# A change to a kernel

A Trainium2 kernel in raw Bass. Each change is traced through the code before it is run; then its result is given, and at the end why.

## The reference

~~~python
import numpy as np
import jax
import jax.numpy as jnp
def _softmax(x, axis=-1):
    return jax.nn.softmax(x, axis=axis)
def _gelu(x):
    return jax.nn.gelu(x, approximate=True)
def _silu(x):
    return jax.nn.silu(x)
def _sigmoid(x):
    return jax.nn.sigmoid(x)
def _layernorm(x, axis=-1, eps=1e-05):
    m = jnp.mean(x, axis=axis, keepdims=True)
    v = jnp.var(x, axis=axis, keepdims=True)
    return (x - m) / jnp.sqrt(v + eps)
def _scatter_add(tgt, idx, src, axis=0):
    return tgt.at[idx].add(src)
def _segment_sum(src, seg, n):
    return jax.ops.segment_sum(src, seg, n)
kernel_name = 'mk_recurrent_d1_jaxref_r8_1856e0'
def setup_inputs(seed: int=0):
    np.random.seed(seed)
    _w = jnp.asarray
    def _L0_attn_setup():
        import math
        import jax, jax.numpy as jnp
        import numpy as np
        N_HEADS = 32
        ALIBI_BIAS_MAX = 8
        def _alibi_slopes(n_heads, alibi_bias_max=8):
            _n = 2 ** math.ceil(math.log2(n_heads))
            m = jnp.arange(1, _n + 1, dtype=jnp.float32) * (alibi_bias_max / _n)
            slopes = 1.0 / jnp.power(2.0, m)
            if _n != n_heads:
                slopes = jnp.concatenate([slopes[1::2], slopes[::2]])[:n_heads]
            return slopes
        key = jax.random.key(seed)
        k1, k2, k3 = jax.random.split(key, 3)
        B, S, D = (1, 256, 512)
        x = jax.random.normal(k1, (B, S, D), dtype=jnp.float32)
        w_qkv = jax.random.normal(k2, (3 * D, D), dtype=jnp.float32) * 0.02
        b_qkv = jnp.zeros((3 * D,), dtype=jnp.float32)
        w_out = jax.random.normal(k3, (D, D), dtype=jnp.float32) * 0.02
        b_out = jnp.zeros((D,), dtype=jnp.float32)
        return {'x': x, 'w_qkv': w_qkv, 'b_qkv': b_qkv, 'w_out': w_out, 'b_out': b_out}
    _L0_attn_in = _L0_attn_setup()
    def _L0_ffn_setup():
        import jax, jax.numpy as jnp
        import numpy as np
        _TRIPLES = [(1, 2, 3), (1, 4, 5), (1, 7, 6), (2, 4, 6), (2, 5, 7), (3, 4, 7), (3, 6, 5)]
        def _oct_struct():
            S = np.zeros((8, 8, 8), np.float32)
            S[0, 0, 0] = 1.0
            for i in range(1, 8):
                S[0, i, i] = 1.0
                S[i, 0, i] = 1.0
                S[i, i, 0] = -1.0
            for a, b, c in _TRIPLES:
                for x, y, z in ((a, b, c), (b, c, a), (c, a, b)):
                    S[x, y, z] = 1.0
                    S[y, x, z] = -1.0
            return jnp.asarray(S)
        S_OCT = _oct_struct()
        N_EMBD = 512
        HIDDEN = 1366
        def ternary_dequant(W):
            scale = jnp.mean(jnp.abs(W))
            Wq = scale * jnp.clip(jnp.round(W / scale), -1.0, 1.0)
            return W + jax.lax.stop_gradient(Wq - W)
        def oct_ternary_linear(xp, W):
            Wq = ternary_dequant(W)
            M = jnp.einsum('jik,jod->koid', S_OCT, Wq)
            return jnp.einsum('...id,koid->...ko', xp, M)
        key = jax.random.key(seed)
        k1, k2, k3, k4 = jax.random.split(key, 4)
        B, T = (2, 256)
        d8, h8 = (N_EMBD // 8, HIDDEN // 8)
        std_in = 1.0 / np.sqrt(N_EMBD)
        std_h = 1.0 / np.sqrt(HIDDEN)
        return {'x': jax.random.normal(k1, (B, T, N_EMBD), jnp.float32), 'w_gate': jax.random.normal(k2, (8, h8, d8), jnp.float32) * std_in, 'w_up': jax.random.normal(k3, (8, h8, d8), jnp.float32) * std_in, 'w_down': jax.random.normal(k4, (8, d8, h8), jnp.float32) * std_h}
    _L0_ffn_in = _L0_ffn_setup()
    _d = {'L0_attn_x': _L0_attn_in['x'], 'L0_attn_w_qkv': _L0_attn_in['w_qkv'], 'L0_attn_b_qkv': _L0_attn_in['b_qkv'], 'L0_attn_w_out': _L0_attn_in['w_out'], 'L0_attn_b_out': _L0_attn_in['b_out'], 'L0_ffn_w_gate': _L0_ffn_in['w_gate'], 'L0_ffn_w_up': _L0_ffn_in['w_up'], 'L0_ffn_w_down': _L0_ffn_in['w_down']}
    _x0 = _d['L0_attn_x']
    _d['L0_attn_x'] = jax.random.normal(jax.random.fold_in(jax.random.key(seed), 1), (2, 1024, 512), dtype=_x0.dtype)
    del _x0
    return _d
def reference(L0_attn_x, L0_attn_w_qkv, L0_attn_b_qkv, L0_attn_w_out, L0_attn_b_out, L0_ffn_w_gate, L0_ffn_w_up, L0_ffn_w_down):
    def _L0_attn_ref(x, w_qkv, b_qkv, w_out, b_out):
        import math
        import jax, jax.numpy as jnp
        import numpy as np
        N_HEADS = 32
        ALIBI_BIAS_MAX = 8
        def _alibi_slopes(n_heads, alibi_bias_max=8):
            _n = 2 ** math.ceil(math.log2(n_heads))
            m = jnp.arange(1, _n + 1, dtype=jnp.float32) * (alibi_bias_max / _n)
            slopes = 1.0 / jnp.power(2.0, m)
            if _n != n_heads:
                slopes = jnp.concatenate([slopes[1::2], slopes[::2]])[:n_heads]
            return slopes
        B, S, D = x.shape
        H = N_HEADS
        hd = D // H
        qkv = jnp.einsum('bsd,od->bso', x, w_qkv) + b_qkv
        q, k, v = jnp.split(qkv, 3, axis=-1)
        q = q.reshape(B, S, H, hd)
        k = k.reshape(B, S, H, hd)
        v = v.reshape(B, S, H, hd)
        scale = 1.0 / math.sqrt(hd)
        scores = jnp.einsum('bqhd,bkhd->bhqk', q, k) * scale
        slopes = _alibi_slopes(H, ALIBI_BIAS_MAX)
        positions = jnp.arange(1 - S, 1, dtype=jnp.float32)
        alibi = slopes[:, None] * positions[None, :]
        scores = scores + alibi[None, :, None, :]
        causal = jnp.arange(S)[:, None] >= jnp.arange(S)[None, :]
        scores = jnp.where(causal[None, None, :, :], scores, jnp.float32(-1000000000.0))
        attn = jax.nn.softmax(scores, axis=-1)
        out = jnp.einsum('bhqk,bkhd->bqhd', attn, v).reshape(B, S, D)
        return jnp.einsum('bsd,od->bso', out, w_out) + b_out
    def _L0_ffn_ref(x, w_gate, w_up, w_down):
        import jax, jax.numpy as jnp
        import numpy as np
        _TRIPLES = [(1, 2, 3), (1, 4, 5), (1, 7, 6), (2, 4, 6), (2, 5, 7), (3, 4, 7), (3, 6, 5)]
        def _oct_struct():
            S = np.zeros((8, 8, 8), np.float32)
            S[0, 0, 0] = 1.0
            for i in range(1, 8):
                S[0, i, i] = 1.0
                S[i, 0, i] = 1.0
                S[i, i, 0] = -1.0
            for a, b, c in _TRIPLES:
                for x, y, z in ((a, b, c), (b, c, a), (c, a, b)):
                    S[x, y, z] = 1.0
                    S[y, x, z] = -1.0
            return jnp.asarray(S)
        S_OCT = _oct_struct()
        N_EMBD = 512
        HIDDEN = 1366
        def ternary_dequant(W):
            scale = jnp.mean(jnp.abs(W))
            Wq = scale * jnp.clip(jnp.round(W / scale), -1.0, 1.0)
            return W + jax.lax.stop_gradient(Wq - W)
        def oct_ternary_linear(xp, W):
            Wq = ternary_dequant(W)
            M = jnp.einsum('jik,jod->koid', S_OCT, Wq)
            return jnp.einsum('...id,koid->...ko', xp, M)
        B, T, D = x.shape
        xp = x.reshape(B, T, 8, D // 8)
        gate = oct_ternary_linear(xp, w_gate).reshape(B, T, -1)
        up = oct_ternary_linear(xp, w_up).reshape(B, T, -1)
        h = jax.nn.silu(gate) * up
        hp = h.reshape(B, T, 8, h.shape[-1] // 8)
        out = oct_ternary_linear(hp, w_down).reshape(B, T, D)
        return out
    x = L0_attn_x
    xn = _layernorm(x, axis=-1)
    s = _L0_attn_ref(xn, L0_attn_w_qkv, L0_attn_b_qkv, L0_attn_w_out, L0_attn_b_out)
    g = _silu(_L0_ffn_ref(xn, L0_ffn_w_gate, L0_ffn_w_up, L0_ffn_w_down))
    x = x + s * g
    return x
_drawn_inputs = setup_inputs
def setup_inputs(seed=0):
    import zlib
    import numpy as np
    out = dict(_drawn_inputs(seed))
    spreads = {'L0_attn_b_qkv': (0.0, 0.8), 'L0_attn_b_out': (0.0, 0.8)}
    factors = {'L0_attn_w_qkv': 8.0,
     'L0_attn_w_out': 8.0,
     'L0_ffn_w_gate': 5.778,
     'L0_ffn_w_up': 5.581,
     'L0_ffn_w_down': 5.571}
    for name, (base, spread) in spreads.items():
        noise = np.random.default_rng([zlib.crc32(name.encode()), seed]).standard_normal(out[name].shape)
        drawn = base * np.exp(spread * noise) if base else spread * noise
        out[name] = jnp.asarray(drawn.astype(out[name].dtype))
    for name, factor in factors.items():
        out[name] = (out[name] * factor).astype(out[name].dtype)
    return out
~~~

## The kernel

This version passes the check below. Parts that the changes do not touch are left out, as marked.

~~~python
import concourse.bass as bass
from concourse import mybir
from contextlib import ExitStack
B, S, D, H = 2, 1024, 512, 32
HD = D // H
T = B * S
P = 128
KT = D // P
CH = 512
NCH = T // CH
TT = CH // P
OC = 8
HO, DO = 1366 // OC, D // OC
HID = OC * HO
HT = -(-HID // P)
GRP = HO // 2
EPS = 1e-5
TRIPLES = [(1, 2, 3), (1, 4, 5), (1, 7, 6), (2, 4, 6), (2, 5, 7), (3, 4, 7), (3, 6, 5)]
QH = 4
NQ = H // QH
QUADS = B * NQ
KB = S // P
TERM_Q = [0, 0, 1, 1, 0, 2]
TERM_K = [0, 1, 0, 1, 2, 0]
ROWS_QK = HD * len(TERM_Q)
ROWS_MAX = ROWS_QK + 3
ROWS_ALL = ROWS_MAX + 3
SLOTS = 3
# ... lines 29 to 32 left out
def octonion():
    by = [[None] * OC for _ in range(OC)]
# ... lines 35 to 45 left out
QK0, V0, GU0, DN0 = 0, 2 * KT, 2 * KT + TT, 2 * KT + TT + 2 * HT
TILES = DN0 + TT
LAST = NCH - 1
LN_AT = [1, 2, 3, 6, 7]
LN_STEPS = 4 + 4 + 1 + 4 + 4
NSIG = 3
def hidden_rows(t):
    return min(P, HID - t * P)
def max_tiles():
    out = []
    for half in range(2):
        for qb in range(4 * half, KB):
            keys = min(CH, P * (qb + 1) - CH * half)
            n = CH // keys
# ... lines 60 to 91 stand in the diff
    q_scr = nc.dram_tensor("q_scr", [B, 3, D, S], bf16, kind="Internal").ap()
    k_scr = nc.dram_tensor("k_scr", [B, 3, D, S], bf16, kind="Internal").ap()
    v_scr = nc.dram_tensor("v_scr", [T, D], f32, kind="Internal").ap()
    g_scr = nc.dram_tensor("g_scr", [T, D], f32, kind="Internal").ap()
    o_scr = nc.dram_tensor("o_scr", [B, 2, NQ, P, CH], f32, kind="Internal").ap()
    r_scr = nc.dram_tensor("r_scr", [B, 2, NQ, QH, CH], f32, kind="Internal").ap()
    xf = x.rearrange("b s d -> (b s) d")
    outf = out.rearrange("b s d -> (b s) d")
    top = ExitStack()
    with top:
        def alloc(stack, name, shape, dt):
            return stack.enter_context(nc.sbuf_tensor(name, shape, dt))
        def sem(name):
            return top.enter_context(nc.semaphore(name))
        psum = top.enter_context(nc.psum_tensor("psum", [P, 8, CH], f32))
        banks = [psum[:, i, :] for i in range(8)]
        identf = alloc(top, "identf", [P, P], f32)
        identb = alloc(top, "identb", [P, P], bf16)
        causal = alloc(top, "causal", [P, P], bf16)
        ones = alloc(top, "ones", [P, P], f32)
        primer = alloc(top, "primer", [P, 16], f32)
        OH = alloc(top, "OH", [P, KT, D], f32r)
        OL = alloc(top, "OL", [P, KT, D], f32r)
        ffn = ExitStack()
# ... lines 116 to 123 stand in the diff
        NG, ND = 2 * 2 * OC * DO, OC * HO
        GN = shared[0:GRP, 0:NG].rearrange("p (w g j d) -> p w g j d", w=2, g=2, j=OC)
        DN = shared[:, NG:NG + ND].rearrange("p (j d) -> p j d", j=OC)
        gtern = shared[0:GRP, NG + ND:NG + ND + NG // 2].bitcast(bf16).rearrange("p (w g j d) -> p w g j d", w=2, g=2, j=OC)
        dtern = shared[:, NG + ND + NG // 2:NG + ND + NG // 2 + ND // 2].bitcast(bf16).rearrange("p (j d) -> p j d", j=OC)
        hid = [alloc(ffn, f"hid{i}", [P, CH], f32) for i in range(NSIG)]
        g_stage = [alloc(ffn, f"g_stage{i}", [P, D], f32) for i in range(2)]
        sig_scale = alloc(ffn, "sig_scale", [P, 1], f32)
        ffn_scale = alloc(ffn, "ffn_scale", [P, 1], f32)
        s_const = sem("s_const")
# ... lines 134 to 167 left out
        def evacuated(c, p):
            return c * TILES + TILES + p + 1
        def pe_gated(pe, c, bank, free, beside):
            for t in range(HT):
                for w in range(2):
                    p, n = GU0 + 2 * t + w, hidden_rows(t)
                    free(c, p)
                    for kt in range(KT):
                        wt = MG[:, kt, w, t * P:t * P + n]
                        nc.tensor.matmul(bank(p)[0:n], wt, X16H[:, kt, :], start=(kt == 0), stop=False)
                        last = nc.tensor.matmul(bank(p)[0:n], wt, X16L[:, kt, :], start=False, stop=(kt == KT - 1))
                    last.then_inc(tile_done, 1)
                    beside(p)
            for t in range(TT):
                p, tok = DN0 + t, slice(t * P, (t + 1) * P)
                free(c, p)
                for k in range(HT):
                    n = hidden_rows(k)
                    if t == 0:
                        pe.wait_ge(hl_done, c * HT + k + 1)
                    nc.tensor.matmul(bank(p), HHs[0:n, k, tok], MD[0:n, k, :], start=(k == 0), stop=False)
                    last = nc.tensor.matmul(bank(p), HLs[0:n, k, tok], MD[0:n, k, :], start=False, stop=(k == HT - 1))
                last.then_inc(tile_done, 1)
                beside(p)
        def act_gated(act, c, bank, beside):
            def high(t):
                n = hidden_rows(t)
                act.wait_ge(evac_done, evacuated(c, GU0 + 2 * t + 1))
                nc.scalar.activation(HHs[0:n, t, :], hid[t % NSIG][0:n], ACT.Identity).then_inc(hh_done, 1)
            for t in range(HT):
                p, n = GU0 + 2 * t, hidden_rows(t)
                act.wait_ge(tile_done, c * TILES + p + 1)
                if t >= NSIG:
                    act.wait_ge(hl_done, c * HT + t - NSIG + 1)
                nc.scalar.activation(hid[t % NSIG][0:n], bank(p)[0:n], ACT.Sigmoid, scale=sig_scale[0:n, 0:1]).then_inc(sig_done, 1)
# ... lines 203 to 206 left out
            for t in range(TT):
                p = DN0 + t
                act.wait_ge(tile_done, c * TILES + p + 1)
                if t >= NSIG:
                    act.wait_ge(evac_done, evacuated(c, p - NSIG))
                nc.scalar.activation(hid[(HT + t) % NSIG][:], bank(p), ACT.Sigmoid, scale=ffn_scale[:, 0:1]).then_inc(sig_done, 1)
                beside(p)
        def dve_gated(dve, c, bank, beside):
            for t in range(HT):
                p, n, h = GU0 + 2 * t, hidden_rows(t), hid[t % NSIG]
                dve.wait_ge(sig_done, c * (HT + TT) + t + 1)
                nc.vector.tensor_tensor(h[0:n], bank(p)[0:n], h[0:n], ALU.mult).then_inc(evac_done, 1)
                beside(p)
                dve.wait_ge(tile_done, c * TILES + p + 2)
# ... lines 221 to 224 left out
            for t in range(TT):
                dve.wait_ge(sig_done, c * (HT + TT) + HT + t + 1)
# ... lines 227 to 235 left out
        def sp_gated(sp, c):
            for t in range(TT):
                sp.wait_ge(evac_done, evacuated(c, DN0 + t))
                sp.dma_start(g_scr[bass.ds(c * CH + t * P, P), :], g_stage[t % 2][:]).then_inc(g_stored[t % 2], 16)
        one = ExitStack()
        with one:
            WH = alloc(one, "WH", [P, KT, 3 * D], f32r)
            WL = alloc(one, "WL", [P, KT, 3 * D], f32r)
            XH = alloc(one, "XH", [P, KT, CH], f32r)
            XL = alloc(one, "XL", [P, KT, CH], f32r)
# ... lines 246 to 272 left out
            RING = 6
            def bank_of(p):
                return banks[2 + p % RING]
            def emptied(c, p):
                if p >= RING:
                    return evacuated(c, p - RING)
                before = max(b for b in range(TILES) if b % RING == p % RING)
# ... lines 280 to 460 left out
            def _(dve):
# ... lines 462 to 529 left out
                for k in range(OC):
                    for i in range(OC):
                        j, sign = OCT[k][i]
                        rows = slice(DO * (i % 2), DO * (i % 2 + 1))
                        last = nc.vector.tensor_scalar(MG[rows, i // 2, :, k * HO:(k + 1) * HO], TTs[rows, :, j, :], sign, None, ALU.mult)
                    last.then_inc(mg_done, 1)
# ... lines 536 to 541 left out
            def _(pe):
                def free(c, p):
                    pe.wait_ge(evac_done, emptied(c, p))
                def qk(c):
                    pe.wait_ge(xl_done, c * 2 * KT + 2 * KT)
                    for m in range(2 * KT):
                        cols = slice(m * P, (m + 1) * P)
                        free(c, QK0 + m)
                        for kt in range(KT):
                            nc.tensor.matmul(bank_of(QK0 + m), WH[:, kt, cols], XH[:, kt, :], start=(kt == 0), stop=False)
                            nc.tensor.matmul(bank_of(QK0 + m), WH[:, kt, cols], XL[:, kt, :], start=False, stop=False)
                            last = nc.tensor.matmul(bank_of(QK0 + m), WL[:, kt, cols], XH[:, kt, :], start=False, stop=(kt == KT - 1))
                        last.then_inc(tile_done, 1)
                def v(c):
                    for t in range(TT):
                        tok, cols = slice(t * P, (t + 1) * P), slice(2 * D, 3 * D)
                        free(c, V0 + t)
                        for kt in range(KT):
                            nc.tensor.matmul(bank_of(V0 + t), XH[:, kt, tok], WH[:, kt, cols], start=(kt == 0), stop=False)
                            nc.tensor.matmul(bank_of(V0 + t), XH[:, kt, tok], WL[:, kt, cols], start=False, stop=False)
                            last = nc.tensor.matmul(bank_of(V0 + t), XL[:, kt, tok], WH[:, kt, cols], start=False, stop=(kt == KT - 1))
                        last.then_inc(tile_done, 1)
# ... lines 564 to 575 left out
                for n in range(NWT):
                    og, kt, _, _ = weight(n)
# ... lines 578 to 581 left out
                    for t in range(TT):
                        last = nc.tensor.transpose(banks[2 + n % RING][:, t * P:(t + 1) * P], wslot[og % 2][:, t, kt * P:(kt + 1) * P], identf[:])
                    last.then_inc(wt_done, 1)
                pe.wait_ge(asum_done, 3)
                pe.wait_ge(xl_done, 2 * KT)
                nc.tensor.matmul(banks[0][:, 0:3], ones[:], asum[:], start=True, stop=True).then_inc(mean_ready, 1)
# ... lines 588 to 590 left out
                for n in range(NTT):
# ... lines 592 to 594 left out
                    dst = banks[n % 2].bitcast(bf16)
                    for jj in range(OC // 2):
                        for g in range(2):
                            at = (jj * 2 + g) * (GRP + 1)
                            for r in range(2):
                                last = nc.tensor.transpose(dst[DO * r:DO * (r + 1), at:at + GRP],
                                                           gtern[:, w, g, jq * (OC // 2) + jj, :], identb[0:GRP, 0:GRP])
                    last.then_inc(tt_done, 1)
# ... lines 603 to 605 left out
                def transpose_down(m):
                    if m >= 2:
                        pe.wait_ge(md_done, m - 1)
                    dst = banks[m % 2].bitcast(bf16)
                    for k in range(OC // 2):
                        last = nc.tensor.transpose(dst[0:hidden_rows(m), k * P:(k + 1) * P],
                                                   mdn[:, k, m * P:m * P + hidden_rows(m)], identb[:])
                    last.then_inc(mdt_done, 1)
                def beside(p):
                    if GU0 <= p < DN0:
                        t, up = divmod(p - GU0, 2)
                        if not up:
                            transpose_down(t)
                            if t + 1 < HT:
                                pe.wait_ge(mg_done, k_of(t + 1) + 1)
                        elif t == HT - 1:
                            pe.wait_ge(md_done, HT)
# ... lines 623 to 625 left out
                pe_gated(pe, 0, bank_of, free, beside)
                with pe.Fori(1, LAST) as c:
                    qk(c)
                    v(c)
                    pe_gated(pe, c, bank_of, free, beside_of(c))
                qk(LAST)
                v(LAST)
        two = ExitStack()
        with two:
# ... lines 635 to 674 stand in the diff
            @block.sync
# ... lines 676 to 693 stand in the diff
                    sp.dma_start(o_scr[bass.ds(t // NQ, 1), c, bass.ds(t % NQ, 1)].rearrange("a b p t -> p (a b) t"), osum[c][:]
                                 ).then_inc(o_stored[c], 16)
# ... lines 696 to 768 stand in the diff
                                                   op1=ALU.subtract).then_inc(max_step, 1)
                    dve.wait_ge(max_step, t * MSTEP + 3)
# ... lines 771 to 856 stand in the diff
                        step(g * SLOTS + s + 1, (s + 1) % SLOTS, True, True)
# ... lines 858 to 863 stand in the diff
            bo_row = alloc(three, "bo_row", [P, D], f32)
            den = alloc(three, "den", [P, CH], f32)
            rec = [alloc(three, f"rec{i}", [P, KT, CH], f32) for i in range(2)]
            num = [alloc(three, f"num{i}", [P, KT, CH], f32) for i in range(2)]
            AH = [alloc(three, f"AH{i}", [P, KT, CH], f32r) for i in range(2)]
            AL = [alloc(three, f"AL{i}", [P, KT, CH], f32r) for i in range(2)]
            gate = [alloc(three, f"gate{i}", [P, TT, D], f32) for i in range(2)]
            xres = [alloc(three, f"xres{i}", [P, TT, D], f32) for i in range(2)]
            scaled = [alloc(three, f"scaled{i}", [P, D], f32) for i in range(2)]
# ... lines 873 to 890 left out
            def _(sp):
                sp.dma_start(den[:], o_scr.rearrange("b c q (h x d) t -> x d (b c q) h t", x=2, d=HD)[1, 0]).then_inc(den_loaded, 16)
# ... lines 893 to 896 left out
                with sp.Fori(0, NCH // 2) as g:
                    for i in range(2):
                        sp.wait_ge(al_done, g * (2 * KT) + i * KT + KT)
                        for kt in range(KT):
                            for u in range(2):
                                rows = slice(QH * HD * u, QH * HD * (u + 1))
                                src = o_scr[bass.ds(g, 1), i, 2 * kt + u].rearrange("a (h x d) t -> x (a h) d t", x=2, d=HD)
                                sp.dma_start(num[i][rows, kt], src[0]).then_inc(sums_loaded[i], 16)
                                src = r_scr[bass.ds(g, 1), i, 2 * kt + u].rearrange("a h t -> (a h) t").unsqueeze(1)
                                sp.dma_start(rec[i][rows, kt], src.to_broadcast([QH, HD, CH])).then_inc(sums_loaded[i], 16)
                        sp.wait_ge(fin_done, g * (2 * TT) + i * TT + TT)
                        for dst, src in ((gate, g_scr), (xres, xf)):
# ... lines 909 to 911 left out
            def _(pool):
                for n, (ring, count) in enumerate(((al_done, 2 * KT), (fin_done, 2 * TT), (proj_read, 2 * TT), (proj_done, 2 * TT))):
                    nc.gpsimd.memset(primer[:, n:n + 1], 0.0).then_inc(ring, count)
                with pool.Fori(0, NCH // 2) as g:
                    for i in range(2):
                        for t in range(TT):
                            n = g * (2 * TT) + i * TT + t
                            pool.wait_ge(gated_done, n + 1)
                            nc.gpsimd.tensor_tensor(fin[:, bass.ds(n, 1), :].rearrange("p a d -> p (a d)"), scaled[t % 2][:], xres[i][:, t, :], ALU.add).then_inc(fin_done, 1)
                            pool.wait_ge(fin_done, n + 1 + 2 * TT)
                            pool.dma_start(outf[bass.ds(g * (2 * CH) + i * CH + t * P, P), :], fin[:, bass.ds(n, 1), :].rearrange("p a d -> p (a d)")).then_inc(fin_stored, 16)
                pool.wait_ge(fin_stored, NCH * TT * 16)
            @block.vector
            def _(dve):
# ... lines 926 to 933 left out
                def finish(c):
                    i = c % 2
                    dve.wait_ge(tok_loaded[i], (c // 2 + 1) * TOK_LOADS * 16)
                    for t in range(TT):
                        n = c * TT + t
                        dve.wait_ge(proj_done, n + 1 + 2 * TT)
                        if n >= 2:
                            dve.wait_ge(fin_done, n - 1 + 2 * TT)
                        nc.vector.tensor_tensor(scaled[t % 2][:], banks[TT * i + t], bo_row[:], ALU.add).then_inc(proj_read, 1)
                        dve.wait_ge(proj_read, n + 1 + 2 * TT)
                        nc.vector.tensor_tensor(scaled[t % 2][:], scaled[t % 2][:], gate[i][:, t, :], ALU.mult).then_inc(gated_done, 1)
# ... lines 945 to 953 left out
            def _(act):
# ... lines 955 to 961 left out
            def _(pe):
                with pe.Fori(0, NCH // 2) as g:
                    for i in range(2):
                        pe.wait_ge(al_done, g * (2 * KT) + i * KT + KT + 2 * KT)
                        for t in range(TT):
                            tok = slice(t * P, (t + 1) * P)
                            pe.wait_ge(proj_read, g * (2 * TT) + i * TT + t + 1)
                            for kt in range(KT):
                                nc.tensor.matmul(banks[TT * i + t], AH[i][:, kt, tok], OH[:, kt, :], start=(kt == 0), stop=False)
                                nc.tensor.matmul(banks[TT * i + t], AH[i][:, kt, tok], OL[:, kt, :], start=False, stop=False)
                                last = nc.tensor.matmul(banks[TT * i + t], AL[i][:, kt, tok], OH[:, kt, :], start=False, stop=(kt == KT - 1))
                            last.then_inc(proj_done, 1)
def alibi_parts():
# ... lines 975 to 978 left out
    parts = []
    for _ in range(3):
# ... lines 981 to 983 left out
    return np.ascontiguousarray(np.stack(parts, axis=1))
# ... lines 985 to 998 left out
~~~

## The check

Each version is built for the chip and then run in the instruction-level simulator with its race detector on. The run must end, and the outputs must be finite and agree with the reference within bounds. A version can fail by a data race, a semaphore race, a deadlock, NaN or inf, wrong values, a read of memory that it has not written, or a refusal by the build. The simulator fills memory that was never written with NaN and refuses most reads of bytes that still belong to an earlier tile.

## Change 1, to the kernel above

~~~diff
--- before.py
+++ after.py
@@ -60,32 +60,51 @@
             for h in range(0, QH, n):
                 out.append((qb, h, min(n, QH - h), CH * half, keys))
     return out
+MRING = 3
 MAXT = max_tiles()
 NMAX = len(MAXT)
-STEPS = [(c, kb) for c in range(S // CH) for kb in range(4 * (c + 1))]
+NITEM = NMAX + 1
+ROWS_AT = 2
+def steps():
+    out = []
+    for c in range(S // CH):
+        out += [(c, [(kb, 0, CH)]) for kb in range(4 * c + 1)]
+        out += [(c, [(4 * c + 2, 0, CH - 2 * P)]), (c, [(4 * c + 1, 0, CH - P), (4 * c + 3, CH - P, P)])]
+    return out
+STEPS = steps()
 NST = len(STEPS)
-COLS = [CH - P * max(0, kb - 4 * c) for c, kb in STEPS]
-DIAG = [kb >= 4 * c for c, kb in STEPS]
-LEAD = 10
-LAG = 2
-PSLOTS = 4
-def interleave(ahead, lead):
+COLS = [sum(w for _, _, w in blocks) for _, blocks in STEPS]
+DIAG = [n for n, (c, blocks) in enumerate(STEPS) if blocks[0][0] >= 4 * c]
+ENDS = [max(n for n, st in enumerate(STEPS) if st[0] == c) for c in range(S // CH)]
+LEAD = 11
+LAG = 3
+PSLOTS = 5
+def position(u, i):
+    if isinstance(u, int) and u == 0:
+        at = i - (i > ROWS_AT)
+        return at, at % MRING
+    if isinstance(u, int) and u == QUADS:
+        return QUADS * NITEM - 1, (QUADS * NITEM - 1) % MRING
+    return u * NITEM - 1 + i, (i - 1) % MRING
+def interleave(first, ahead, lead):
     main = []
-    for n in range(NST + LAG):
-        if n < NST:
-            main += [("scores", n, pair, 2 * COLS[n] + 2 * P * DIAG[n]) for pair in range(2)]
+    for n in range(NST):
+        main += [("scores", 0, (n, pair), 2 * COLS[n]) for pair in range(2)]
         if n >= LAG:
-            main.append(("products", n - LAG, 0, 4 * COLS[n - LAG]))
-    tiles = ([(1, j) for j in range(LEAD, NMAX)] if ahead else []) + ([(2, j) for j in range(LEAD)] if lead else [])
-    cost = [MAXT[j][2] * MAXT[j][4] + 64 for _, j in tiles]
+            main.append(("products", 0, n - LAG, 4 * COLS[n - LAG]))
+        elif not first:
+            main.append(("products", -1, NST + n - LAG, 4 * COLS[NST + n - LAG]))
+    items = [(1, i) for i in range(LEAD, NITEM)] if ahead else []
+    items += [(2, i) for i in (range(LEAD) if lead else [ROWS_AT])] if ahead else []
+    cost = [P if i == ROWS_AT else MAXT[i - (i > ROWS_AT)][2] * MAXT[i - (i > ROWS_AT)][4] + 64 for _, i in items]
     whole, done, out, spent = sum(m[3] for m in main), 0, [], 0
     for m in main:
         out.append(m[:3])
         done += m[3]
-        while tiles and (spent + cost[0] / 2) * whole <= done * (sum(cost) + spent):
+        while items and (spent + cost[0] / 2) * whole <= done * (sum(cost) + spent):
             spent += cost.pop(0)
-            out.append(("maximum", *tiles.pop(0)))
-    return out + [("maximum", *x) for x in tiles]
+            out.append(("maximum", *items.pop(0)))
+    return out + [("maximum", *x) for x in items]
 def program(nc, x, w_qkv, b_qkv, w_out, b_out, w_gate, w_up, w_down, alibi, out):
     f32, f32r, bf16, f16 = mybir.dt.float32, mybir.dt.float32r, mybir.dt.bfloat16, mybir.dt.float16
     ALU, ACT, AX = mybir.AluOpType, mybir.ActivationFunctionType, mybir.AxisListType
@@ -116,8 +135,8 @@
         top.enter_context(ffn)
         MG = alloc(ffn, "MG", [P, KT, 2, HID], f16)
         MD = alloc(ffn, "MD", [P, HT, D], f16)
-        X16H = alloc(ffn, "X16H", [P, KT, CH], f16)
-        X16L = alloc(ffn, "X16L", [P, KT, CH], f16)
+        X16 = alloc(ffn, "X16", [P, 2, KT, CH], f16)
+        X16H, X16L = X16[:, 0], X16[:, 1]
         shared = alloc(ffn, "shared", [P, HT * CH], f32)
         HHs = shared[:, 0:HT * CH // 2].bitcast(f16).rearrange("p (t n) -> p t n", t=HT)
         HLs = shared[:, HT * CH // 2:].bitcast(f16).rearrange("p (t n) -> p t n", t=HT)
@@ -635,40 +654,44 @@
             Qs = [alloc(two, f"Qs{i}", [P, QH, S], bf16) for i in range(SLOTS)]
             Ks = [alloc(two, f"Ks{i}", [P, QH, S], bf16) for i in range(SLOTS)]
             Vs = [alloc(two, f"Vs{i}", [P, KB, 2 * QH * HD], f32) for i in range(SLOTS)]
-            probs = [alloc(two, f"probs{i}", [P, QH, CH], f32) for i in range(PSLOTS)]
+            probs = [alloc(two, f"probs{i}", [P, QH, CH], f32) for i in range(PSLOTS - 1)]
+            probs.append(X16[:].rearrange("p a k t -> p (a k t)").bitcast(f32).rearrange("p (h t) -> p h t", h=QH))
             mx = [alloc(two, f"mx{i}", [P, QH, KB], f32) for i in range(2)]
             mx2 = [alloc(two, f"mx2{i}", [P, QH, KB // 2], f32) for i in range(2)]
+            idle = alloc(two, "idle", [P, 1], f32)
             mrest = alloc(two, "mrest", [P, QH * KB], f32)
             mparts = alloc(two, "mparts", [P, 3, QH * KB], bf16)
             mrows = alloc(two, "mrows", [3 * QH * KB, P], bf16)
             osum = [alloc(two, f"osum{i}", [P, CH], f32) for i in range(2)]
-            fixed = sem("fixed")
+            stack_ones = sem("stack_ones")
+            v_ones = sem("v_ones")
             stacked = [sem(f"stacked{i}") for i in range(SLOTS)]
             max_filled = sem("max_filled")
             max_read = sem("max_read")
             max_step = sem("max_step")
-            mt_filled = sem("mt_filled")
-            mt_copied = sem("mt_copied")
             m_stacked = sem("m_stacked")
             s_filled = sem("s_filled")
             exp_done = sem("exp_done")
+            masked_done = sem("masked_done")
             pv_done = sem("pv_done")
             o_copied = sem("o_copied")
             o_stored = [sem(f"o_stored{i}") for i in range(2)]
             NLOAD = 2 * len(TERM_Q) + 2
             MSTEP = 5
             s_bank = [psum[:, 0:2, :], psum[:, 2:4, :]]
-            m_bank = [banks[4], banks[5]]
-            pv_bank, mt_bank = banks[6], banks[7]
+            m_bank = [banks[4], banks[5], banks[7]]
+            pv_bank = banks[6]
             gated_banks = [banks[i] for i in (0, 1, 2, 3, 6)]
             FRING = len(gated_banks)
-            early = [(0, j) for j in range(NMAX)] + [(1, j) for j in range(LEAD)]
-            EARLY_PER_TILE = 2
+            early = [(0, i) for i in range(NITEM) if i != ROWS_AT] + [(1, i) for i in range(LEAD)]
+            EARLY_FROM, EARLY_GU, EARLY_DN = 6, 2, 5
             def gated_bank(p):
                 return gated_banks[(p - GU0) % FRING]
             def early_beside(p):
-                at = (p - GU0) * EARLY_PER_TILE
-                return early[at:at + EARLY_PER_TILE]
+                def before(p):
+                    gu = min(max(p - GU0 - EARLY_FROM, 0), 2 * HT - EARLY_FROM)
+                    return gu * EARLY_GU + max(p - DN0, 0) * EARLY_DN
+                return early[before(p):] if p == TILES - 1 else early[before(p):before(p + 1)]
             def stack_uses(t, s):
                 return ((t - s) // SLOTS + 1) * NLOAD * 16
             block = two.enter_context(nc.Block())
@@ -676,18 +699,22 @@
             def _(sp):
                 def load(t, s, free):
                     if free:
-                        sp.wait_ge(pv_done, (t - SLOTS) * NST + NST + PSLOTS)
+                        sp.wait_ge(s_filled, (t - SLOTS) * (2 * NST) + 2 * NST)
                     b, hq = t // NQ, t % NQ
                     for n, (qp, kp) in enumerate(zip(TERM_Q, TERM_K)):
                         rows = slice(n * HD, (n + 1) * HD)
                         for dst, scr, part in ((Qs, q_scr, qp), (Ks, k_scr, kp)):
                             sp.dma_start(dst[s][rows], scr[bass.ds(b, 1), part, bass.ds(hq * (QH * HD), QH * HD)].rearrange("a (h d) t -> d (a h) t", d=HD)
                                          ).then_inc(stacked[s], 16)
+                    if not free:
+                        sp.wait_ge(stack_ones, 2 * SLOTS)
                     sp.dma_start(Ks[s][ROWS_QK:ROWS_MAX], alibi[bass.ds(hq * QH, QH)].rearrange("h r t -> r h t")).then_inc(stacked[s], 16)
+                    if free:
+                        sp.wait_ge(pv_done, (t - SLOTS) * NST + NST + PSLOTS)
                     sp.dma_start(Vs[s][:, :, 0:QH * HD], v_scr[bass.ds(b * S, S), bass.ds(hq * (QH * HD), QH * HD)].rearrange("(k p) c -> p k c", p=P)
                                  ).then_inc(stacked[s], 16)
                 def maximum(t, s):
-                    sp.wait_ge(mt_copied, t + 1)
+                    sp.wait_ge(max_read, position(t + 1, ROWS_AT)[0] + 1 + MRING)
                     sp.dma_start(Qs[s][ROWS_MAX:ROWS_ALL], mrows[:]).then_inc(m_stacked, 16)
                 def store(t, c):
                     sp.wait_ge(o_copied, t * 2 + c + 1)
@@ -696,73 +723,85 @@
                 def step(t, s, ahead, lead):
                     if lead:
                         load(t + 2, (s + 2) % SLOTS, True)
+                    store(t - 1, 1)
                     store(t, 0)
                     if ahead:
                         maximum(t + 1, (s + 1) % SLOTS)
-                    store(t, 1)
-                sp.wait_ge(fixed, 3 * SLOTS)
                 load(0, 0, False)
                 load(1, 1, False)
+                sp_gated(sp, LAST)
                 load(2, 2, False)
-                sp_gated(sp, LAST)
                 maximum(0, 0)
                 store(0, 0)
                 maximum(1, 1)
-                store(0, 1)
                 with sp.Fori(0, 4) as g:
                     for s in range(SLOTS):
                         step(g * SLOTS + s + 1, (s + 1) % SLOTS, True, True)
                 step(13, 1, True, True)
                 step(14, 2, True, False)
                 step(15, 0, False, False)
+                store(15, 1)
                 for c in range(2):
                     sp.wait_ge(o_stored[c], QUADS * 16 + 16)
                     sp.wait_ge(g_stored[c], NCH * TT // 2 * 16 + 16)
             @block.gpsimd
             def _(pool):
-                for i in range(SLOTS):
-                    nc.gpsimd.memset(Qs[i][ROWS_QK:P], 1.0).then_inc(fixed, 1)
-                    nc.gpsimd.memset(Ks[i][ROWS_QK:P], 1.0).then_inc(fixed, 1)
-                pool.wait_ge(fixed, 2 * SLOTS)
-                for i in range(SLOTS):
-                    nc.gpsimd.memset(Vs[i][:, :, QH * HD:], 1.0).then_inc(fixed, 1)
-                for n, (ring, count) in enumerate(((exp_done, 2), (max_read, 2), (pv_done, PSLOTS), (mt_filled, 1), (m_stacked, 16),
+                for n, (ring, count) in enumerate(((exp_done, 2), (max_read, MRING), (pv_done, PSLOTS), (m_stacked, 16),
                                                    (o_stored[0], 16), (o_stored[1], 16))):
                     nc.gpsimd.memset(primer[:, n:n + 1], 0.0).then_inc(ring, count)
+                for i in range(SLOTS):
+                    nc.gpsimd.memset(Vs[i][:, :, QH * HD:], 1.0).then_inc(v_ones, 1)
                 pool_gated(pool, LAST)
+                with pool.Fori(0, QUADS) as t:
+                    for m, n in enumerate(DIAG):
+                        pool.wait_ge(exp_done, t * (2 * NST) + 2 * n + 2 + 2)
+                        nc.gpsimd.tensor_tensor(idle[:], primer[:, 0:1], primer[:, 0:1], ALU.add)
+                        for _, at, _ in STEPS[n][1]:
+                            square = probs[n % PSLOTS][:, :, at:at + P]
+                            last = nc.gpsimd.affine_select(out=square, in_=square, compare_op=ALU.is_ge, fill=0.0, base=0,
+                                                           channel_multiplier=-1, pattern=[[0, QH], [1, P]])
+                        last.then_inc(masked_done, 1)
             @block.scalar
             def _(act):
-                def step(t):
+                def step(t, first):
                     for n in range(NST):
                         for pair in range(2):
                             act.wait_ge(s_filled, t * (2 * NST) + 2 * n + pair + 1)
                             act.wait_ge(pv_done, t * NST + n + 1)
                             nc.scalar.activation(probs[n % PSLOTS][:, 2 * pair:2 * pair + 2, 0:COLS[n]], s_bank[pair][:, :, 0:COLS[n]],
                                                  ACT.Exp, scale=1.0 / INV_SCALE).then_inc(exp_done, 1)
-                        if n == 4 + LAG - 1:
-                            copy_out(t, 0, 3)
-                    copy_out(t, 1, NST - 1)
+                        if n == LAG - 1 and not first:
+                            copy_out(t - 1, 1, ENDS[1])
+                        if n == ENDS[0] + LAG:
+                            copy_out(t, 0, ENDS[0])
                 def copy_out(t, c, n):
                     act.wait_ge(pv_done, t * NST + n + 1 + PSLOTS)
                     act.wait_ge(o_stored[c], t * 16 + 16)
                     nc.scalar.activation(osum[c][:], pv_bank, ACT.Copy).then_inc(o_copied, 1)
                 act_gated(act, LAST, gated_bank, lambda p: None)
-                with act.Fori(0, QUADS) as t:
-                    step(t)
+                step(0, True)
+                with act.Fori(0, 5) as g:
+                    for i in range(3):
+                        step(g * 3 + i + 1, False)
+                copy_out(QUADS - 1, 1, ENDS[1])
             @block.vector
             def _(dve):
-                def read_max(t, j, s):
-                    qb, h, n, k0, keys = MAXT[j]
-                    dve.wait_ge(max_filled, t * NMAX + j + 1)
+                def read_max(t, i, s):
+                    at, bank = position(t, i)
+                    dve.wait_ge(max_filled, at + 1)
+                    if i == ROWS_AT:
+                        dve.wait_ge(m_stacked, t * 16)
+                        nc.vector.tensor_copy(mrows[:], m_bank[bank][0:3 * QH * KB, 0:P // 2].bitcast(bf16)).then_inc(max_read, 1)
+                        return
+                    qb, h, n, k0, keys = MAXT[i - (i > ROWS_AT)]
                     dst = mx[s][:, h:h + n, qb:qb + 1] if k0 == 0 else mx2[s][:, h:h + n, qb - 4:qb - 3]
-                    nc.vector.tensor_reduce(dst, m_bank[j % 2][:, 0:n * keys].rearrange("p (n k) -> p n k", n=n), AX.X, ALU.max
+                    nc.vector.tensor_reduce(dst, m_bank[bank][:, 0:n * keys].rearrange("p (n k) -> p n k", n=n), AX.X, ALU.max
                                             ).then_inc(max_read, 1)
                 def parts(t, s):
-                    dve.wait_ge(max_read, t * NMAX + NMAX + 2)
+                    dve.wait_ge(max_read, position(t, NITEM - 1)[0] + 1 + MRING)
                     nc.vector.tensor_tensor(mx[s][:, :, 4:8], mx[s][:, :, 4:8], mx2[s][:], ALU.max).then_inc(max_step, 1)
                     flat = mx[s][:].rearrange("p h q -> p (h q)")
                     dve.wait_ge(max_step, t * MSTEP + 1)
-                    dve.wait_ge(mt_filled, t + 1)
                     nc.vector.tensor_scalar(mparts[:, 0, :], flat, -1.0, None, ALU.mult).then_inc(max_step, 1)
                     dve.wait_ge(max_step, t * MSTEP + 2)
                     nc.vector.scalar_tensor_tensor(out=mrest[:], in0=flat, scalar=-1.0, in1=mparts[:, 0, :], op0=ALU.mult,
@@ -771,86 +810,85 @@
                     nc.vector.tensor_copy(mparts[:, 1, :], mrest[:]).then_inc(max_step, 1)
                     dve.wait_ge(max_step, t * MSTEP + 4)
                     nc.vector.tensor_tensor(mparts[:, 2, :], mrest[:], mparts[:, 1, :], ALU.subtract).then_inc(max_step, 1)
-                def rows(t):
-                    dve.wait_ge(mt_filled, t + 2)
-                    dve.wait_ge(m_stacked, t * 16 + 16)
-                    nc.vector.tensor_copy(mrows[:], mt_bank[0:3 * QH * KB, 0:P // 2].bitcast(bf16)).then_inc(mt_copied, 1)
-                def finish(t, s):
-                    parts(t, s)
-                    rows(t)
                 def beside(p):
-                    for t, j in early_beside(p):
-                        read_max(t, j, t % 2)
-                        if (t, j) == (0, NMAX - 1):
-                            finish(0, 0)
+                    for t, i in early_beside(p):
+                        read_max(t, i, t)
+                        if (t, i) == (0, NITEM - 1):
+                            parts(0, 0)
+                for i in range(SLOTS):
+                    nc.vector.memset(Qs[i][ROWS_QK:P], 1.0).then_inc(stack_ones, 1)
+                    nc.vector.memset(Ks[i][ROWS_QK:P], 1.0).then_inc(stack_ones, 1)
                 dve_gated(dve, LAST, gated_bank, beside)
-                for j in range(LEAD, NMAX):
-                    read_max(1, j, 1)
-                finish(1, 1)
+                for i in range(LEAD, NITEM):
+                    read_max(1, i, 1)
+                parts(1, 1)
                 with dve.Fori(1, QUADS // 2) as g:
                     for s in range(2):
-                        t = g * 2 + s
-                        for j in range(NMAX):
-                            read_max(t, j, s)
-                        finish(t, s)
+                        for i in range(NITEM):
+                            read_max(g * 2 + s, i, s)
+                        parts(g * 2 + s, s)
+                read_max(QUADS, ROWS_AT, 0)
             @block.tensor
             def _(pe):
-                def fill_max(t, j, s):
-                    qb, h, n, k0, keys = MAXT[j]
-                    if j == 0:
+                def fill_max(t, i, s):
+                    at, bank = position(t, i)
+                    if i == 0:
+                        if isinstance(t, int) and t == 0:
+                            pe.wait_ge(stack_ones, 2 * SLOTS)
                         pe.wait_ge(stacked[s], stack_uses(t, s))
-                    pe.wait_ge(max_read, t * NMAX + j + 1)
+                    pe.wait_ge(max_read, at + 1)
+                    if i == ROWS_AT:
+                        pe.wait_ge(max_step, t * MSTEP)
+                        nc.tensor.transpose(m_bank[bank][0:3 * QH * KB, 0:P // 2].bitcast(bf16), mparts[:].rearrange("p r n -> p (r n)"), identb[:]
+                                            ).then_inc(max_filled, 1)
+                        return
+                    qb, h, n, k0, keys = MAXT[i - (i > ROWS_AT)]
                     masked = k0 + keys == (qb + 1) * P
-                    for i in range(n):
-                        dst = m_bank[j % 2][:, i * keys:(i + 1) * keys]
-                        last = nc.tensor.matmul(dst, Qs[s][0:ROWS_MAX, h + i, qb * P:(qb + 1) * P], Ks[s][0:ROWS_MAX, h + i, k0:k0 + keys],
+                    for hh in range(n):
+                        dst = m_bank[bank][:, hh * keys:(hh + 1) * keys]
+                        last = nc.tensor.matmul(dst, Qs[s][0:ROWS_MAX, h + hh, qb * P:(qb + 1) * P], Ks[s][0:ROWS_MAX, h + hh, k0:k0 + keys],
                                                 start=True, stop=not masked)
                         if masked:
                             last = nc.tensor.matmul(dst[:, keys - P:keys], identb[:], causal[:], start=False, stop=True)
                     last.then_inc(max_filled, 1)
-                def transpose_max(t):
-                    pe.wait_ge(max_step, t * MSTEP + MSTEP)
-                    nc.tensor.transpose(mt_bank[0:3 * QH * KB, 0:P // 2].bitcast(bf16), mparts[:].rearrange("p r n -> p (r n)"), identb[:]
-                                        ).then_inc(mt_filled, 1)
                 def scores(t, n, pair, s):
-                    c, kb = STEPS[n]
+                    c, blocks = STEPS[n]
                     pe.wait_ge(exp_done, t * (2 * NST) + 2 * n + pair + 1)
                     for h in range(2):
-                        last = nc.tensor.matmul(s_bank[pair][:, h, 0:COLS[n]], Ks[s][0:ROWS_ALL, 2 * pair + h, kb * P:(kb + 1) * P],
-                                                Qs[s][0:ROWS_ALL, 2 * pair + h, (c + 1) * CH - COLS[n]:(c + 1) * CH], start=True, stop=not DIAG[n])
-                        if DIAG[n]:
-                            last = nc.tensor.matmul(s_bank[pair][:, h, 0:P], causal[:], identb[:], start=False, stop=True)
+                        for kb, at, cols in blocks:
+                            last = nc.tensor.matmul(s_bank[pair][:, h, at:at + cols], Ks[s][0:ROWS_ALL, 2 * pair + h, kb * P:(kb + 1) * P],
+                                                    Qs[s][0:ROWS_ALL, 2 * pair + h, (c + 1) * CH - cols:(c + 1) * CH], start=True, stop=True)
                     last.then_inc(s_filled, 1)
                 def products(t, n, s):
-                    c, kb = STEPS[n]
-                    pe.wait_ge(exp_done, t * (2 * NST) + 2 * n + 2 + 2)
-                    if kb == 0 and not (isinstance(t, int) and t == 0 and c == 0):
+                    c, blocks = STEPS[n]
+                    if n in DIAG:
+                        pe.wait_ge(masked_done, t * len(DIAG) + DIAG.index(n) + 1)
+                    else:
+                        pe.wait_ge(exp_done, t * (2 * NST) + 2 * n + 2 + 2)
+                    if blocks[0][0] == 0 and not (isinstance(t, int) and t == 0 and c == 0):
                         pe.wait_ge(o_copied, t * 2 + c)
-                    for h in range(QH):
-                        last = nc.tensor.matmul(pv_bank[32 * h:32 * h + 32, CH - COLS[n]:CH], Vs[s][:, kb, h::QH],
-                                                probs[n % PSLOTS][:, h, 0:COLS[n]], start=(kb == 0), stop=(kb == 4 * c + 3))
+                    for kb, at, cols in blocks:
+                        for h in range(QH):
+                            last = nc.tensor.matmul(pv_bank[32 * h:32 * h + 32, CH - cols:CH], Vs[s][:, kb, h::QH],
+                                                    probs[n % PSLOTS][:, h, at:at + cols], start=(kb == 0), stop=(kb == 4 * c + 3))
                     last.then_inc(pv_done, 1)
                 def step(t, s, ahead, lead):
                     pe.wait_ge(m_stacked, t * 16 + 32)
-                    for kind, a, b in interleave(ahead, lead):
+                    for kind, a, b in interleave(isinstance(t, int) and t == 0, ahead, lead):
                         if kind == "scores":
-                            scores(t, a, b, s)
+                            scores(t, *b, s)
                         elif kind == "products":
-                            products(t, a, s)
+                            products(t + a, b, (s + a) % SLOTS)
                         else:
                             fill_max(t + a, b, (s + a) % SLOTS)
-                            if (a, b) == ((2, 1) if lead else (1, NMAX - 1)):
-                                transpose_max(t + 1)
                 def free(c, p):
                     if p - GU0 >= FRING:
                         pe.wait_ge(evac_done, evacuated(c, p - FRING))
                 def beside(p):
-                    for t, j in early_beside(p):
-                        fill_max(t, j, t)
-                        if (t, j) == (1, 1):
-                            transpose_max(0)
-                pe.wait_ge(fixed, 3 * SLOTS)
+                    for t, i in early_beside(p):
+                        fill_max(t, i, t)
                 pe_gated(pe, LAST, gated_bank, free, beside)
+                pe.wait_ge(v_ones, SLOTS)
                 step(0, 0, True, True)
                 with pe.Fori(0, 4) as g:
                     for s in range(SLOTS):
@@ -858,6 +896,8 @@
                 step(13, 1, True, True)
                 step(14, 2, True, False)
                 step(15, 0, False, False)
+                for n in range(NST - LAG, NST):
+                    products(15, n, 0)
         ffn.close()
         three = ExitStack()
         with three:
~~~

### Trace

1. The diff in order.
   - `MRING`, `NITEM`, `steps()`, `DIAG`, `ENDS`, `LAG` 3, `PSLOTS` 5, `position` and `interleave` are new or changed.
   - `X16` becomes one tensor with two views, and the last `probs` slot aliases it.
   - `idle` is added.
   - `fixed` becomes `stack_ones` plus `v_ones`, the `mt_*` semaphores go, and `masked_done` comes.
   - Bank 7 joins `m_bank`. The early schedule changes.
   - SP reorders loads, `sp_gated` and stores.
   - Pool masks `probs` after exp; ACT moves `copy_out`.
   - DVE takes the stack memsets; PE drops the causal matmul from `scores` and lets products cross quads.

2. `steps()` by hand.
   - For c=0 the steps are kb 0 (512 columns), kb 2 (256), and kb 1 with kb 3 (384+128).
   - For c=1 they are kb 0 to 4, then kb 6, then kb 5 with 7. NST = 10, `DIAG` = [0,1,2,7,8,9], `ENDS` = [2,9].
   - NST is a multiple of 5, so `n % PSLOTS` continues across quads.
   - Packed blocks take columns 0:384 and 384:512 of one bank, each a single matmul with `start=True`. The second start clears bits and not data, as the Trainium skill's PSUM page states, and neither block accumulates further.

3. Does the product accumulation survive kb order 0,2,1,3? `start=(kb == 0)` covers all 512 columns first, and the others add into `CH - cols:CH`. `stop` falls on kb 3 or 7, which is last. Each head has its own 32-partition quadrant.

4. Is the aliased `probs[4]` safe? `X16` holds 2·4·512 f16 = 8192 bytes, and 4·512 f32 is 8192 bytes. `ffn` closes after block two. ACT first writes it at t=0, n=4, after `s_filled` ≥ 9. PE increments that after all of `pe_gated`, and matmuls complete in program order (TensorE page). Space grows only by `idle`.

5. Probability slots. ACT waits `pv_done` ≥ t·10+n+1 with 5 primed, so product G−5 is finished before slot G is overwritten. PE issues that product after scores n−2, so no cycle arises. On a diagonal step products wait `masked_done` ≥ 6t+index+1, and Pool waits `exp_done` ≥ 20t+2n+4, which means both pairs with 2 primed.

6. Two squares in one step, increment on the second only: could the first still be open? Each Q7 core runs its queue FIFO and owns the same partitions in both instructions, and completion needs all eight cores. The first square is then written. `primer[:, 0:1]` was set before the `exp_done` primer it waits on.

7. Output copies. ACT copies (t−1,1) after exp n=2 and waits for all products of t−1; PE issues the last of them after scores n=2. It copies (t,0) after exp n=5, and product 2 follows scores 5. Product 3 waits `o_copied` ≥ 2t+1; product 0 of the next quad waits 2t+2. No product enters `pv_bank` before its copy. SP stores (t−1,1) then (t,0), the same order, and the last is `store(15, 1)`.

8. Maximum ring.
   - Half 0 gives 27 tiles and half 1 gives 11, so NMAX = 38 and NITEM = 39.
   - u=0 has positions 0..37; u=1 starts at 38 with bank (0−1)%3 = 2 = 38%3.
   - 39 divides by 3, so banks continue. u=15 ends at 622, and `QUADS` gives 623, bank 2.
   - PE waits `max_read` ≥ at+1 with 3 primed, so item at−3 was read.

9. Rows item. PE waits `max_step` ≥ 5u, which `parts(u−1)` provides. Was the removed `mt_filled` wait needed for `mparts`? `parts(t)` waits for the last item of t, and the rows item of t, which followed the transpose, precedes it. DVE waits `m_stacked` ≥ 16u before rewriting `mrows`, so the DMA of quad u−2 has landed. `maximum(15)` waits 623+1+3 = 627, and the increments total 624+3.

10. Early schedule. `early` has 38+11 = 49 entries.
    - Up to `DN0` 32 are placed, then 5 each (32..36, 37..41, 42..46), and the last tile takes 47..48.
    - Entry 40, the rows item (1,2), falls in DN tile 1, with entry 37, whose read triggers `parts(0, 0)`.
    - PE has already completed that tile, so ACT and DVE reach the same `beside` without PE. No cycle there. The interior of `dve_gated` is left out.

11. Stacks and loads.
    - Rows 96:128 are set by DVE; the alibi DMA waits `stack_ones` 6, and PE waits it too before the first fill.
    - Qs and Ks reload after `s_filled` of quad t−3; earlier fills precede those scores on PE.
    - Vs reloads after `pv_done` of t−3. In SP step t this needs products of t−1, issued at PE step t, n=2, whose entry needs only `maximum(t)` from SP step t−1.
    - `stacked` counts all 14 loads, Vs included, and `v_ones` is awaited before step 0.

12. Bank reuse at step 0. Gated tiles use banks 0,1,2,3,6. `step(0)` waits `m_stacked` 32, and `maximum(0, 0)` follows `sp_gated`, which waited `evac_done` for every DN tile. That is enough for the scores and for `pv_bank`.

13. Mask meaning. Partition is key, last dimension is query, `-p + j >= 0` keeps j ≥ p, and `at` is each block's diagonal square. Below-diagonal keys become 0.

14. What does exp yield before the mask? Future keys now carry no negative term. Head 0 has slope 2^−0.25 ≈ 0.84, so a key 127 ahead adds about 107 to the argument, beyond 88.7 where fp32 exp overflows. Infinities therefore arise in upper entries of `probs`. `affine_select` replaces exactly these with `fill=0.0`, if it selects and does not multiply; the Trainium skill does not say. No product reads the square before `masked_done`, and entries outside it are causal and bounded by the row maximum. The output stays finite under a true select; a simulator objecting to an intermediate infinity would stop here.

15. Weighing. Counters, rings and bank handovers all close. The riskiest new access is ACT's write of `probs[4]` over `X16`, closed by `act.wait_ge(s_filled, t * (2 * NST) + 2 * n + pair + 1)`. One open hazard is the overflow before masking, which would show as an infinity on the way. The check names finite outputs, so a pass is forecast with that reservation.

Verdict before the run: it passes the check (chance of passing: 62 in 100).

### Result

The version produced NaN or inf.

~~~text
NonfiniteError: dt.float32@psum_set:[[4096, 128], [1, 1024]]_acted has 324 nonfinite elements, 0.2471923828125%
~~~

## Why change 1 failed

Another version passed the same check. Against the failing version (the hunks that bear on the fault; 3 others are left out):

~~~diff
--- before.py
+++ after.py
@@ -752,15 +750,6 @@
                 for i in range(SLOTS):
                     nc.gpsimd.memset(Vs[i][:, :, QH * HD:], 1.0).then_inc(v_ones, 1)
                 pool_gated(pool, LAST)
-                with pool.Fori(0, QUADS) as t:
-                    for m, n in enumerate(DIAG):
-                        pool.wait_ge(exp_done, t * (2 * NST) + 2 * n + 2 + 2)
-                        nc.gpsimd.tensor_tensor(idle[:], primer[:, 0:1], primer[:, 0:1], ALU.add)
-                        for _, at, _ in STEPS[n][1]:
-                            square = probs[n % PSLOTS][:, :, at:at + P]
-                            last = nc.gpsimd.affine_select(out=square, in_=square, compare_op=ALU.is_ge, fill=0.0, base=0,
-                                                           channel_multiplier=-1, pattern=[[0, QH], [1, P]])
-                        last.then_inc(masked_done, 1)
             @block.scalar
             def _(act):
                 def step(t, first):
@@ -856,15 +845,13 @@
                     pe.wait_ge(exp_done, t * (2 * NST) + 2 * n + pair + 1)
                     for h in range(2):
                         for kb, at, cols in blocks:
-                            last = nc.tensor.matmul(s_bank[pair][:, h, at:at + cols], Ks[s][0:ROWS_ALL, 2 * pair + h, kb * P:(kb + 1) * P],
-                                                    Qs[s][0:ROWS_ALL, 2 * pair + h, (c + 1) * CH - cols:(c + 1) * CH], start=True, stop=True)
+                            scored = nc.tensor.matmul(s_bank[pair][:, h, at:at + cols], Ks[s][0:ROWS_ALL, 2 * pair + h, kb * P:(kb + 1) * P],
+                                                    Qs[s][0:ROWS_ALL, 2 * pair + h, (c + 1) * CH - cols:(c + 1) * CH], start=True, stop=n not in DIAG)
+                            last = nc.tensor.matmul(s_bank[pair][:, h, at:at + P], causal[:], identb[:], start=False, stop=True) if n in DIAG else scored
                     last.then_inc(s_filled, 1)
                 def products(t, n, s):
                     c, blocks = STEPS[n]
-                    if n in DIAG:
-                        pe.wait_ge(masked_done, t * len(DIAG) + DIAG.index(n) + 1)
-                    else:
-                        pe.wait_ge(exp_done, t * (2 * NST) + 2 * n + 2 + 2)
+                    pe.wait_ge(exp_done, t * (2 * NST) + 2 * n + 2 + 2)
                     if blocks[0][0] == 0 and not (isinstance(t, int) and t == 0 and c == 0):
                         pe.wait_ge(o_copied, t * 2 + c)
                     for kb, at, cols in blocks:
~~~

The message reports non-finite results of an activation reading PSUM: 128 partitions by 1024 fp32, which is `s_bank[pair][:, :, 0:COLS[n]]` at width 512, so the `ACT.Exp`. It names no step; the first diagonal step of the first quad, pair 0, is likely.

Change 1 removed the `causal` matmul from `scores` and masked after the exponential, with `affine_select` on Pool. Exp therefore saw future keys, whose score may exceed the row maximum, since that maximum is taken under the causal mask. Head 0 has slope 2^-0.25, about 0.841, and a key 127 ahead adds 106.8; head 1 has 0.707 and adds 89.8. fp32 exp overflows above about 88.7. ALiBi alone, taking equal products and the query's own key as maximum, gives 253 + 3 = 256 overflows in one square. The reported 324 is of that size; query-key differences move it.

The repair's `causal[:], identb[:], start=False` matmul puts the mask into the scores before Exp, and the Pool selects go. This cures the overflow rather than hiding it.

The rule is the simulator's, from the message: a non-finite activation result stops the run. Products wait for `masked_done`, so a chip would be unharmed if `affine_select` truly replaces values.

The trace in hindsight. Step 14 reached the cause, and step 15 weighed it wrongly. Step 14 computed "about 107" against 88.7, concluded that "Infinities therefore arise in upper entries of `probs`", asked whether `fill=0.0` removes them before a product reads them, and added that "a simulator objecting to an intermediate infinity would stop here". Step 15 assumed that only outputs count: "The check names finite outputs". The failure list above also has "NaN or inf" without that limit. Once step 14 had found the infinity certain, that entry of the list applied, whatever `affine_select` does.

The code showed it directly: `nc.scalar.activation(probs[n % PSLOTS]...` runs with no mask before it, while the version before the change had `causal[:], identb[:]` in `scores`.

Step 14 named head 0 only; head 1 crosses the limit too. These counts hold on recount: NST 10, NMAX 38, 49 early entries, and 627 for the last `maximum`. The simulator stopped at the Exp, so the failing run confirms nothing about the later waits.

To carry over. When a causal mask moves from before an exponential to after it, compute the largest unmasked argument, positional bias included, against the fp32 limit. This simulator rejects a non-finite activation result even if a later select would overwrite it.
